# Ordering the Pool engine's setup writes (distance iota, constants, the constant rows of the key operand) in a hand-synchronised fused attention and FP4 FFN kernel

A Trainium2 kernel in raw Bass, reviewed for correctness before it was run.

## The reference

~~~python
import numpy as np
import jax
import jax.numpy as jnp
def _softmax(x, axis=-1):
    return jax.nn.softmax(x, axis=axis)
def _gelu(x):
    return jax.nn.gelu(x, approximate=True)
def _silu(x):
    return jax.nn.silu(x)
def _sigmoid(x):
    return jax.nn.sigmoid(x)
def _layernorm(x, axis=-1, eps=1e-05):
    m = jnp.mean(x, axis=axis, keepdims=True)
    v = jnp.var(x, axis=axis, keepdims=True)
    return (x - m) / jnp.sqrt(v + eps)
def _scatter_add(tgt, idx, src, axis=0):
    return tgt.at[idx].add(src)
def _segment_sum(src, seg, n):
    return jax.ops.segment_sum(src, seg, n)
kernel_name = 'mk_prb_d1_jaxref_r8_c27448'
def setup_inputs(seed: int=0):
    np.random.seed(seed)
    _w = jnp.asarray
    def _L0_attn_setup():
        import jax, jax.numpy as jnp
        import numpy as np
        EMBED_DIM = 128
        NUM_HEADS = 16
        HEAD_DIM = EMBED_DIM // NUM_HEADS
        ALPHA = 1.0
        def _power_law_mask(seq_len, dtype):
            pos = jnp.arange(seq_len)
            delta = pos[None, :] - pos[:, None]
            log_d = jnp.log(jnp.maximum(delta, 0).astype(jnp.float32) + 1.0)
            mask = jnp.where(delta > 0, (-ALPHA * log_d).astype(dtype), jnp.zeros((), dtype))
            mask = jnp.where(delta < 0, jnp.asarray(-jnp.inf, dtype), mask)
            return mask
        key = jax.random.key(seed)
        k1, k2, k3 = jax.random.split(key, 3)
        B, S, D = (2, 256, EMBED_DIM)
        hidden_states = jax.random.normal(k1, (B, S, D), dtype=jnp.float32)
        w_attn = jax.random.normal(k2, (D, 3 * D), dtype=jnp.float32) * D ** (-0.5)
        b_attn = jnp.zeros((3 * D,), dtype=jnp.float32)
        w_proj = jax.random.normal(k3, (D, D), dtype=jnp.float32) * D ** (-0.5)
        b_proj = jnp.zeros((D,), dtype=jnp.float32)
        return {'hidden_states': hidden_states, 'w_attn': w_attn, 'b_attn': b_attn, 'w_proj': w_proj, 'b_proj': b_proj}
    _L0_attn_in = _L0_attn_setup()
    def _L0_ffn_setup():
        import jax, jax.numpy as jnp
        import numpy as np
        BLOCK = 16
        _GRID = jnp.array([0.0, 0.5, 1.0, 1.5, 2.0, 3.0, 4.0, 6.0], dtype=jnp.float32)
        _MID = jnp.array([0.25, 0.75, 1.25, 1.75, 2.5, 3.5, 5.0], dtype=jnp.float32)
        def fp4_quant_dequant(x):
            shape = x.shape
            xb = x.reshape(shape[:-1] + (shape[-1] // BLOCK, BLOCK))
            scale = jnp.max(jnp.abs(xb), axis=-1, keepdims=True) / 6.0
            scale = jnp.maximum(scale, jnp.float32(1e-12))
            xn = xb / scale
            idx = jnp.searchsorted(_MID, jnp.abs(xn))
            q = _GRID[idx] * jnp.sign(xn) * scale
            return q.reshape(shape)
        def fp4_linear(x, w):
            xq = fp4_quant_dequant(x)
            wq = fp4_quant_dequant(w)
            return jnp.einsum('bsk,nk->bsn', xq, wq)
        key = jax.random.key(seed)
        k1, k2, k3, k4 = jax.random.split(key, 4)
        H, I = (128, 352)
        x = jax.random.normal(k1, (4, 512, H), dtype=jnp.float32)
        w_gate = jax.random.normal(k2, (I, H), dtype=jnp.float32) * 0.02
        w_up = jax.random.normal(k3, (I, H), dtype=jnp.float32) * 0.02
        w_down = jax.random.normal(k4, (H, I), dtype=jnp.float32) * 0.02
        return {'x': x, 'w_gate': w_gate, 'w_up': w_up, 'w_down': w_down}
    _L0_ffn_in = _L0_ffn_setup()
    _d = {'L0_attn_hidden_states': _L0_attn_in['hidden_states'], 'L0_attn_w_attn': _L0_attn_in['w_attn'], 'L0_attn_b_attn': _L0_attn_in['b_attn'], 'L0_attn_w_proj': _L0_attn_in['w_proj'], 'L0_attn_b_proj': _L0_attn_in['b_proj'], 'L0_ffn_w_gate': _L0_ffn_in['w_gate'], 'L0_ffn_w_up': _L0_ffn_in['w_up'], 'L0_ffn_w_down': _L0_ffn_in['w_down']}
    _x0 = _d['L0_attn_hidden_states']
    _d['L0_attn_hidden_states'] = jax.random.normal(jax.random.fold_in(jax.random.key(seed), 1), (1, 2048, 128), dtype=_x0.dtype)
    del _x0
    return _d
def reference(L0_attn_hidden_states, L0_attn_w_attn, L0_attn_b_attn, L0_attn_w_proj, L0_attn_b_proj, L0_ffn_w_gate, L0_ffn_w_up, L0_ffn_w_down):
    def _L0_attn_ref(hidden_states, w_attn, b_attn, w_proj, b_proj):
        import jax, jax.numpy as jnp
        import numpy as np
        EMBED_DIM = 128
        NUM_HEADS = 16
        HEAD_DIM = EMBED_DIM // NUM_HEADS
        ALPHA = 1.0
        def _power_law_mask(seq_len, dtype):
            pos = jnp.arange(seq_len)
            delta = pos[None, :] - pos[:, None]
            log_d = jnp.log(jnp.maximum(delta, 0).astype(jnp.float32) + 1.0)
            mask = jnp.where(delta > 0, (-ALPHA * log_d).astype(dtype), jnp.zeros((), dtype))
            mask = jnp.where(delta < 0, jnp.asarray(-jnp.inf, dtype), mask)
            return mask
        B, S, D = hidden_states.shape
        H, hd = (NUM_HEADS, HEAD_DIM)
        scaling = hd ** (-0.5)
        qkv = hidden_states @ w_attn + b_attn
        q, k, v = jnp.split(qkv, 3, axis=-1)
        q = q.reshape(B, S, H, hd).transpose(0, 2, 1, 3)
        k = k.reshape(B, S, H, hd).transpose(0, 2, 1, 3)
        v = v.reshape(B, S, H, hd).transpose(0, 2, 1, 3)
        scores = jnp.einsum('bhqd,bhkd->bhqk', q, k) * scaling
        scores = scores + _power_law_mask(S, scores.dtype)[None, None]
        attn = jax.nn.softmax(scores, axis=-1)
        out = jnp.einsum('bhqk,bhkd->bhqd', attn, v)
        out = out.transpose(0, 2, 1, 3).reshape(B, S, D)
        out = out @ w_proj + b_proj
        return out
    def _L0_ffn_ref(x, w_gate, w_up, w_down):
        import jax, jax.numpy as jnp
        import numpy as np
        BLOCK = 16
        _GRID = jnp.array([0.0, 0.5, 1.0, 1.5, 2.0, 3.0, 4.0, 6.0], dtype=jnp.float32)
        _MID = jnp.array([0.25, 0.75, 1.25, 1.75, 2.5, 3.5, 5.0], dtype=jnp.float32)
        def fp4_quant_dequant(x):
            shape = x.shape
            xb = x.reshape(shape[:-1] + (shape[-1] // BLOCK, BLOCK))
            scale = jnp.max(jnp.abs(xb), axis=-1, keepdims=True) / 6.0
            scale = jnp.maximum(scale, jnp.float32(1e-12))
            xn = xb / scale
            idx = jnp.searchsorted(_MID, jnp.abs(xn))
            q = _GRID[idx] * jnp.sign(xn) * scale
            return q.reshape(shape)
        def fp4_linear(x, w):
            xq = fp4_quant_dequant(x)
            wq = fp4_quant_dequant(w)
            return jnp.einsum('bsk,nk->bsn', xq, wq)
        gate = fp4_linear(x, w_gate)
        y = fp4_linear(x, w_up)
        h = jax.nn.silu(gate) * y
        return fp4_linear(h, w_down)
    x = L0_attn_hidden_states
    xn = _layernorm(x, axis=-1)
    x = x + _L0_attn_ref(xn, L0_attn_w_attn, L0_attn_b_attn, L0_attn_w_proj, L0_attn_b_proj) + _L0_ffn_ref(xn, L0_ffn_w_gate, L0_ffn_w_up, L0_ffn_w_down)
    return x
_drawn_inputs = setup_inputs
def setup_inputs(seed=0):
    import zlib
    import numpy as np
    out = dict(_drawn_inputs(seed))
    spreads = {'L0_attn_b_attn': (0.0, 0.1), 'L0_attn_b_proj': (0.0, 0.1)}
    factors = {'L0_ffn_w_gate': 5.728, 'L0_ffn_w_up': 5.454, 'L0_ffn_w_down': 5.471}
    for name, (base, spread) in spreads.items():
        noise = np.random.default_rng([zlib.crc32(name.encode()), seed]).standard_normal(out[name].shape)
        drawn = base * np.exp(spread * noise) if base else spread * noise
        out[name] = jnp.asarray(drawn.astype(out[name].dtype))
    for name, factor in factors.items():
        out[name] = (out[name] * factor).astype(out[name].dtype)
    return out
~~~

## The kernel before

This version failed with a data race:

~~~text
RaceCondition: Serialization hazard (Pool instruction with Q7 core 4 writing SBUF partitions 64-79 then Pool instruction with Q7 core 0 writing SBUF partitions 64-79): the earlier instruction is Pool instruction #20 and engine Pool is only synchronized with Pool instructions through #12 when the current instruction issues; two Q7 cores both reading, or both writing, the same 16 SBUF partitions at the same time can corrupt data and hang the Pool engine (seen on trn2 hardware). Make the Pool engine wait for the earlier instruction's completion before it issues the current one.
Earlier instruction:
I-271 :  PL Iota out=[dt.int32@ring_set:[[8192, 128], [1, 2048]]] pattern=[[-1, 2048]] base=1921 channel_multiplier=1  update:S[iota_ready]++1
Current instruction:
I-272 :  PL Memset out=[dt.float32@kop_set+1048576:[[16384, 11], [1, 16384]]] mode=Const constant=1065369599  update:S[ones_rows]++1
~~~

~~~python
from contextlib import ExitStack
import concourse.bass as bass
from concourse import mybir
F32 = mybir.dt.float32
BF16 = mybir.dt.bfloat16
I32 = mybir.dt.int32
ALU = mybir.AluOpType
ACT = mybir.ActivationFunctionType
AX_X = mybir.AxisListType.X
P = 128
S, D = 2048, 128
NT = S // P
NH = 16
HD = D // NH
SCALE = float(HD) ** -0.5
GQ = 512
NG = S // GQ
TPG = GQ // P
NQ = NH // 4
PARTS = 3
ROWS = PARTS * PARTS * HD
ROWS_M = ROWS + PARTS
F = 352
BLK = 16
FCH = [(0, 128), (128, 128), (256, 96)]
XW = S + 6 * P + F
NB = XW // BLK
VC = HD + 1
RING = 4
NEG = -1e30
EPS = 1e-5
BELOW_TIE = 1.0 - 3 * 2.0 ** -23
EXPONENT = 0x7F800000
ROUND = 1.5 * 2.0 ** 22
LEAD_STEPS = 5
DVE_SHARE = (1, 4)
def on_vector(n):
    num, den = DVE_SHARE
    return (n + 1) * num // den != n * num // den
def plan():
    units = [(g, hq) for g in range(NG) for hq in range(NQ)]
    steps = [(u, b) for u, (g, _) in enumerate(units) for b in reversed(range(TPG * g, NT))]
    maxes = []
    for u, (g, hq) in enumerate(units):
        for a in range(TPG):
            for j in range(4):
                for c in range(g, NG):
                    work = TPG - a if c == g else TPG
                    maxes.append((("max", u, a, j, c), work))
        maxes.append((("rows", u), 0))
    step_work = [4 * min(b - TPG * units[u][0] + 1, TPG) for u, b in steps]
    unit0 = sum(w for (u, b), w in zip(steps, step_work) if u == 0)
    lead = unit0 + LEAD_STEPS * 16
    order, done, ahead = [], 0, 0
    i = 0
    while ahead < lead:
        order.append(maxes[i][0])
        ahead += maxes[i][1]
        i += 1
    late = []
    for n in range(len(steps) + 4):
        if n < len(steps):
            order.append(("st",) + steps[n])
            done += step_work[n]
            while i < len(maxes) and ahead < done + lead:
                order.append(maxes[i][0])
                ahead += maxes[i][1]
                i += 1
        if 1 <= n <= len(steps):
            order.append(("weigh",) + steps[n - 1])
        for at, item in list(late):
            if at <= n:
                order.append(item)
                late.remove((at, item))
        if 2 <= n <= len(steps) + 1:
            u, b = steps[n - 2]
            order.append(("pv", u, b))
            if b == TPG * units[u][0]:
                late.append((n + 1, ("close", u)))
                if units[u][1] == NQ - 1:
                    late.append((n + 2, ("project", units[u][0])))
    order += [item for _, item in late]
    return units, steps, order
def build(nc, x, w_attn, b_attn, w_proj, b_proj, w_gate, w_up, w_down, out):
    units, steps, order = plan()
    max_items = [o for o in order if o[0] == "max"]
    max_no = {o: n for n, o in enumerate(max_items)}
    step_no = {s: n for n, s in enumerate(steps)}
    work_items = [o for o in order if o[0] in ("max", "rows")]
    work_no = {o: n for n, o in enumerate(work_items)}
    last_max = {u: max(max_no[o] for o in max_items if o[1] == u) for u in range(len(units))}
    pair_vec = [on_vector(n) for n in range(2 * len(steps))]
    def weighed(n, vec):
        return sum(1 for v in pair_vec[:n] if v == vec)
    def parts_of(u):
        g, hq = units[u]
        return g, hq, len(range(g, NG))
    with ExitStack() as ctx:
        def sb(name, shape, dt):
            return ctx.enter_context(nc.sbuf_tensor(name, shape, dt))
        def sem(name):
            return ctx.enter_context(nc.semaphore(name))
        psum = ctx.enter_context(nc.psum_tensor("psum", [P, 8, 512], F32))
        xin = sb("xin", [P, NT, D], F32)
        xw = sb("xw", [P, XW], F32)
        ring = sb("ring", [P, 2 * RING, 2, GQ], F32)
        ring_flat = ring[:].rearrange("p a b c -> p (a b c)")
        qv = ring_flat[:, 0:XW]
        qc = ring_flat[:, XW:2 * XW]
        xqT = ring_flat[:, XW:XW + S]
        kop = sb("kop", [P, NH, S], BF16)
        qop = sb("qop", [P, 2, NH, GQ], BF16)
        ffn = qop[:, 1, :, :].rearrange("p a b -> p (a b)").bitcast(F32)
        fbuf = ffn[:, 0:8 * F].rearrange("p (s k f) -> p s k f", s=2, k=4)
        dist = sb("dist", [P, S], F32)
        disti = ring_flat[:, 0:S].bitcast(I32)
        vaug = sb("vaug", [P, NT, VC * NH + 32 - VC], F32)
        attT = sb("attT", [P, NQ, GQ], F32)
        xnT = attT[:].rearrange("p a b -> p (a b)")
        osb = sb("osb", [P, 2, GQ], F32)
        hT = sb("hT", [P, 2, 3, P], F32)
        rz = hT[:].rearrange("p a b c -> p (a b c)")[:, 0:GQ]
        wa = sb("wa", [P, 3 * D], F32)
        wp = sb("wp", [P, NQ, D], F32)
        wgT = sb("wgT", [P, F], F32)
        wuT = sb("wuT", [P, F], F32)
        wdT = sb("wdT", [P, 3, D], F32)
        bqk = sb("bqk", [P, 2], F32)
        brow = sb("brow", [1, 2 * D], F32)
        ones = sb("ones", [1, P], F32)
        identf = sb("identf", [P, P], F32)
        identb = sb("identb", [P, P], BF16)
        tri_q = sb("tri_q", [P, P], BF16)
        tri_k = sb("tri_k", [P, P], BF16)
        sel = sb("sel", [P, P], F32)
        st1 = sb("st1", [P, 6, NT], F32)
        amax = sb("amax", [P, NB], F32)
        sc = sb("sc", [P, NB], F32)
        famax = sb("famax", [P, 2, F // BLK], F32)
        fsc = sb("fsc", [P, 2, F // BLK], F32)
        qf = osb
        qr = ring_flat[:, 2 * XW:2 * XW + 2 * GQ].rearrange("p (t n) -> p t n", t=2)
        qpart = sb("qpart", [P, 2, PARTS, GQ], BF16)
        mxp = sb("mxp", [P, 2, TPG * 4, NG], F32)
        mneg = sb("mneg", [P, 2, TPG, 4], F32)
        mres = sb("mres", [P, 2, 2, TPG, 4], F32)
        mpart = sb("mpart", [P, 2, TPG, PARTS, 4], BF16)
        mrow = sb("mrow", [4 * PARTS, 2, GQ], BF16)
        parts_dram = nc.dram_tensor("parts_dram", [2, PARTS, P, S], BF16, kind="Internal").ap()
        x_loaded = sem("x_loaded")
        w_loaded = sem("w_loaded")
        zeroed = sem("zeroed")
        pool_seq = sem("pool_seq")
        consts_ready = sem("consts_ready")
        iota_ready = sem("iota_ready")
        vec_seq = sem("vec_seq")
        var_ready = sem("var_ready")
        std_ready = sem("std_ready")
        xn_ready = sem("xn_ready")
        xnT_psum = sem("xnT_psum")
        xnT_ready = sem("xnT_ready")
        qkv_psum = sem("qkv_psum")
        qk_f32 = sem("qk_f32")
        part1_ready = sem("part1_ready")
        rest1_ready = sem("rest1_ready")
        part2_ready = sem("part2_ready")
        part3_ready = sem("part3_ready")
        v_ready = sem("v_ready")
        parts_stored = [sem(f"parts_stored{i}") for i in range(2)]
        kop_loaded = [sem(f"kop_loaded{c}") for c in range(NG)]
        qop_loaded = [sem(f"qop_loaded{c}") for c in range(NG)]
        ones_rows = sem("ones_rows")
        round_ready = sem("round_ready")
        wq_ready = sem("wq_ready")
        xq_ready = sem("xq_ready")
        xqT_psum = sem("xqT_psum")
        xqT_ready = sem("xqT_ready")
        wT_psum = sem("wT_psum")
        wT_ready = sem("wT_ready")
        gu_psum = sem("gu_psum")
        eg_ready = sem("eg_ready")
        gu_used = sem("gu_used")
        fround_ready = sem("fround_ready")
        hq_seq = sem("hq_seq")
        hq_ready = sem("hq_ready")
        hT_psum = sem("hT_psum")
        hT_ready = sem("hT_ready")
        down_psum = sem("down_psum")
        down_used = sem("down_used")
        act_seq = sem("act_seq")
        scores_psum = sem("scores_psum")
        max_used = sem("max_used")
        mparts_ready = sem("mparts_ready")
        mT_psum = sem("mT_psum")
        mT_ready = sem("mT_ready")
        mrow_loaded = [sem(f"mrow_loaded{i}") for i in range(2)]
        st_psum = sem("st_psum")
        exp_done = sem("exp_done")
        weighed_vec = sem("weighed_vec")
        weighed_pool = sem("weighed_pool")
        pv_done = sem("pv_done")
        o_ready = sem("o_ready")
        z_psum = sem("z_psum")
        att_ready = sem("att_ready")
        proj_psum = sem("proj_psum")
        fin_ready = sem("fin_ready")
        stored = sem("stored")
        block = ctx.enter_context(nc.Block())
        def work_bank(n):
            return 4 + n % 2
        def out_bank(u):
            return 6 + u % 2
        x_t = x[0].rearrange("(t p) d -> p t d", p=P)
        out_t = out[0].rearrange("(t p) d -> p t d", p=P)
        N_W = 13
        def load_qop(sp, g):
            cols = slice(GQ * g, GQ * (g + 1))
            sp.wait_ge(parts_stored[0], 16 * (g + 1))
            for i in range(PARTS):
                for j in range(PARTS):
                    r = HD * (PARTS * i + j)
                    sp.dma_start(qop[r:r + HD, g % 2, :, :],
                                 parts_dram[0, i, :, cols].rearrange("(h d) n -> d h n", d=HD)
                                 ).then_inc(qop_loaded[g], 16)
        def weigh(eng, ops, u, b, vec, signal):
            g = units[u][0]
            d = b - TPG * g
            n = P * min(d + 1, TPG)
            s = step_no[(u, b)]
            x0 = S - P - P * d
            for pr in range(2):
                k = 2 * s + pr
                if pair_vec[k] != vec:
                    continue
                eng.wait_ge(exp_done, k + 1)
                slot = ring[:, k % (2 * RING), :, 0:n]
                w = dist[:, x0:x0 + n].rearrange("p (o n) -> p o n", o=1).to_broadcast([P, 2, n])
                ops.tensor_tensor(slot, slot, w, ALU.mult).then_inc(signal, 1)
        @block.sync
        def _(sp):
            for c in range(NG):
                sp.dma_start(xin[:, TPG * c:TPG * (c + 1), :], x_t[:, TPG * c:TPG * (c + 1), :]).then_inc(x_loaded, 16)
            sp.dma_start(wa[:], w_attn).then_inc(w_loaded, 16)
            sp.dma_start(bqk[:], b_attn[0:2 * D].rearrange("(t p) -> p t", p=P),
                         allow_slow_non_contiguous=True).then_inc(w_loaded, 16)
            sp.dma_start(brow[:, 0:D], b_attn[2 * D:3 * D].rearrange("(a n) -> a n", a=1)).then_inc(w_loaded, 16)
            sp.dma_start(brow[:, D:2 * D], b_proj.rearrange("(a n) -> a n", a=1)).then_inc(w_loaded, 16)
            sp.wait_ge(zeroed, 2)
            for m, w in enumerate((w_gate, w_up)):
                o = S + 3 * P * m
                sp.dma_start(xw[:, o:o + 2 * P].rearrange("p (t k) -> p t k", t=2),
                             w[0:2 * P, :].rearrange("(t p) k -> p t k", p=P)).then_inc(w_loaded, 16)
                sp.dma_start(xw[0:F - 2 * P, o + 2 * P:o + 3 * P], w[2 * P:F, :]).then_inc(w_loaded, 16)
            sp.dma_start(xw[:, S + 6 * P:XW], w_down).then_inc(w_loaded, 16)
            for j in range(4):
                sp.dma_start(wp[32 * j:32 * j + HD, :, :],
                             w_proj.rearrange("(q j d) n -> j d q n", j=4, d=HD)[j]).then_inc(w_loaded, 16)
            for c in range(NG):
                cols = slice(GQ * c, GQ * (c + 1))
                for t in range(2):
                    n = 2 * c + t
                    sp.wait_ge(part3_ready, n + 1)
                    sp.dma_start(parts_dram[t, :, :, cols].rearrange("i p n -> p i n"),
                                 qpart[:, t]).then_inc(parts_stored[t], 16)
                sp.wait_ge(parts_stored[1], 16 * (c + 1))
                if c == 0:
                    sp.wait_ge(ones_rows, 1)
                for i in range(PARTS):
                    for j in range(PARTS):
                        r = HD * (PARTS * i + j)
                        sp.dma_start(kop[r:r + HD, :, cols],
                                     parts_dram[1, j, :, cols].rearrange("(h d) n -> d h n", d=HD)
                                     ).then_inc(kop_loaded[c], 16)
                if c == 0:
                    load_qop(sp, 0)
            sp.wait_ge(parts_stored[0], 16 * NG)
            sp.wait_ge(hT_psum, NT)
            load_qop(sp, 1)
            for o in order:
                if o[0] == "rows":
                    u = o[1]
                    g, hq, _ = parts_of(u)
                    sp.wait_ge(mT_ready, u + 1)
                    for i in range(PARTS):
                        sp.dma_start(qop[ROWS + i:ROWS + i + 1, g % 2, 4 * hq:4 * hq + 4, :],
                                     mrow[4 * i:4 * i + 4, u % 2, :]).then_inc(mrow_loaded[u % 2], 16)
                if o[0] == "st" and o[2] == TPG * units[o[1]][0] and units[o[1]][1] == NQ - 1:
                    g = units[o[1]][0]
                    if g + 2 < NG:
                        sp.wait_ge(st_psum, 2 * (step_no[(o[1], o[2])] + 1))
                        load_qop(sp, g + 2)
                if o[0] == "project":
                    g = o[1]
                    sp.wait_ge(fin_ready, g + 1)
                    sp.dma_start(out_t[:, TPG * g:TPG * (g + 1), :],
                                 xin[:, TPG * g:TPG * (g + 1), :]).then_inc(stored, 16)
            sp.wait_ge(stored, 16 * NG)
        @block.gpsimd
        def _(pool):
            g_ = nc.gpsimd
            g_.memset(xw[:, S:S + 6 * P], 0.0).then_inc(zeroed, 1)
            g_.memset(wp[:], 0.0).then_inc(zeroed, 1)
            g_.memset(ones[:], 1.0).then_inc(pool_seq, 1)
            g_.memset(identf[:], 0.0).then_inc(pool_seq, 1)
            g_.memset(identb[:], 0.0).then_inc(pool_seq, 1)
            g_.memset(tri_q[:], 0.0).then_inc(pool_seq, 1)
            g_.memset(tri_k[:], 0.0).then_inc(pool_seq, 1)
            g_.memset(sel[:], 0.0).then_inc(pool_seq, 1)
            pool.wait_ge(pool_seq, 6)
            for m in (identf, identb):
                g_.affine_select(out=m[:], in_=m[:], compare_op=ALU.not_equal, fill=1.0, base=0,
                                 pattern=[[-1, P]], channel_multiplier=1).then_inc(consts_ready, 1)
            g_.affine_select(out=tri_q[:], in_=tri_q[:], compare_op=ALU.is_ge, fill=NEG, base=0,
                             pattern=[[1, P]], channel_multiplier=-1).then_inc(consts_ready, 1)
            g_.affine_select(out=tri_k[:], in_=tri_k[:], compare_op=ALU.is_ge, fill=NEG, base=0,
                             pattern=[[-1, P]], channel_multiplier=1).then_inc(consts_ready, 1)
            g_.affine_select(out=sel[:].rearrange("p (j d) -> p j d", j=4), in_=sel[:].rearrange("p (j d) -> p j d", j=4),
                             compare_op=ALU.not_equal, fill=1.0, base=-HD,
                             pattern=[[-32, 4], [0, 32]], channel_multiplier=1).then_inc(consts_ready, 1)
            g_.memset(vaug[:].rearrange("p a b -> p (a b)"), 1.0).then_inc(consts_ready, 1)
            g_.iota(disti, pattern=[[-1, S]], base=S - P + 1, channel_multiplier=1).then_inc(iota_ready, 1)
            ones_bits = kop[64:ROWS_M, :, :].rearrange("p a b -> p (a b)").bitcast(F32)
            g_.memset(ones_bits, 1.00195305347442626953125).then_inc(ones_rows, 1)
            pool.wait_ge(round_ready, 1)
            w = slice(S, XW)
            wb = slice(S // BLK, NB)
            g_.tensor_tensor(qv[:, w], qv[:, w], qc[:, w], ALU.add).then_inc(pool_seq, 1)
            pool.wait_ge(pool_seq, 7)
            g_.tensor_tensor(qv[:, w], qv[:, w], qc[:, w], ALU.subtract).then_inc(pool_seq, 1)
            pool.wait_ge(pool_seq, 8)
            g_.tensor_tensor(qv[:, w].rearrange("p (a b) -> p a b", b=BLK), qv[:, w].rearrange("p (a b) -> p a b", b=BLK),
                             sc[:, wb].rearrange("p (a o) -> p a o", o=1).to_broadcast([P, NB - S // BLK, BLK]),
                             ALU.mult).then_inc(wq_ready, 1)
            for t in range(NT):
                s = t % 2
                pool.wait_ge(fround_ready, t + 1)
                g_.tensor_tensor(fbuf[:, s, 2], fbuf[:, s, 2], fbuf[:, s, 3], ALU.add).then_inc(hq_seq, 1)
                pool.wait_ge(hq_seq, 2 * t + 1)
                g_.tensor_tensor(fbuf[:, s, 2], fbuf[:, s, 2], fbuf[:, s, 3], ALU.subtract).then_inc(hq_seq, 1)
                pool.wait_ge(hq_seq, 2 * t + 2)
                g_.tensor_tensor(fbuf[:, s, 2].rearrange("p (a b) -> p a b", b=BLK),
                                 fbuf[:, s, 2].rearrange("p (a b) -> p a b", b=BLK),
                                 fsc[:, s].rearrange("p (a o) -> p a o", o=1).to_broadcast([P, F // BLK, BLK]),
                                 ALU.mult).then_inc(hq_ready, 1)
            for o in order:
                if o[0] == "weigh":
                    weigh(pool, g_, o[1], o[2], False, weighed_pool)
        @block.scalar
        def _(act):
            a_ = nc.scalar
            act.wait_ge(var_ready, 1)
            a_.activation(st1[:, 3], st1[:, 2], ACT.Sqrt).then_inc(std_ready, 1)
            for c in range(NG):
                act.wait_ge(xnT_psum, c + 1)
                a_.activation(xnT[:, GQ * c:GQ * (c + 1)], psum[:, c, :], ACT.Identity).then_inc(xnT_ready, 1)
            act.wait_ge(w_loaded, 16 * N_W)
            for c in range(NG):
                for t in range(2):
                    n = 2 * c + t
                    act.wait_ge(qkv_psum, 3 * c + t + 1)
                    if c >= 1:
                        act.wait_ge(part3_ready, n - 1)
                    a_.activation(qf[:, t], psum[:, 4 + t, :], ACT.Identity, bias=bqk[:, t:t + 1]).then_inc(qk_f32, 1)
                    act.wait_ge(qk_f32, n + 1)
                    if c >= 1:
                        act.wait_ge(parts_stored[t], 16 * c)
                    a_.activation(qpart[:, t, 0], qf[:, t], ACT.Identity).then_inc(part1_ready, 1)
                    act.wait_ge(rest1_ready, n + 1)
                    a_.activation(qpart[:, t, 1], qr[:, t], ACT.Identity).then_inc(part2_ready, 1)
                act.wait_ge(qkv_psum, 3 * c + 3)
                act.wait_ge(consts_ready, 6)
                for a in range(TPG):
                    ins = a_.activation(
                        vaug[:, TPG * c + a, 0:VC * NH].rearrange("p (h e) -> p h e", e=VC)[:, :, 0:HD],
                        psum[:, 6, P * a:P * (a + 1)].rearrange("p (h d) -> p h d", d=HD), ACT.Identity)
                ins.then_inc(v_ready, 1)
            act.wait_ge(wT_psum, 3)
            a_.activation(wgT[:], psum[:, 7, 0:F], ACT.Identity).then_inc(wT_ready, 1)
            a_.activation(wuT[:], psum[:, 4, 0:F], ACT.Identity).then_inc(wT_ready, 1)
            for m, (_, k) in enumerate(FCH):
                ins = a_.activation(wdT[0:k, m], psum[0:k, 5, P * m:P * (m + 1)], ACT.Identity)
                ins.then_inc(wT_ready, 1)
            for c in range(NG):
                act.wait_ge(xqT_psum, c + 1)
                a_.activation(xqT[:, GQ * c:GQ * (c + 1)], psum[:, c, :], ACT.Identity).then_inc(xqT_ready, 1)
            for t in range(NT + 1):
                if t < NT:
                    act.wait_ge(gu_psum, t + 1)
                    if t >= 2:
                        act.wait_ge(fround_ready, t - 1)
                    a_.activation(fbuf[:, t % 2, 0], psum[:, 2 * (t % 2), 0:F], ACT.Exp, scale=-1.0).then_inc(eg_ready, 1)
                if t >= 1:
                    q = t - 1
                    act.wait_ge(hT_psum, q + 1)
                    if q >= 2:
                        act.wait_ge(down_psum, q - 1)
                    for m, (_, k) in enumerate(FCH):
                        ins = a_.activation(hT[0:k, q % 2, m], psum[0:k, 4 + q % 2, P * m:P * (m + 1)], ACT.Identity)
                    ins.then_inc(hT_ready, 1)
            for o in order:
                if o[0] == "st":
                    _, u, b = o
                    s = step_no[(u, b)]
                    n = P * min(b - TPG * units[u][0] + 1, TPG)
                    for pr in range(2):
                        k = 2 * s + pr
                        act.wait_ge(st_psum, k + 1)
                        if s >= RING:
                            act.wait_ge(pv_done, s - RING + 1)
                        a_.activation(ring[:, k % (2 * RING), :, 0:n], psum[:, 2 * pr:2 * pr + 2, 0:n],
                                      ACT.Exp, scale=SCALE).then_inc(exp_done, 1)
                if o[0] == "rows":
                    u = o[1]
                    act.wait_ge(mT_psum, u + 1)
                    if u >= 2:
                        act.wait_ge(mrow_loaded[u % 2], 16 * PARTS * (u // 2))
                    w = work_no[o]
                    a_.activation(mrow[:, u % 2, :], psum[0:4 * PARTS, work_bank(w), 0:GQ // 2].bitcast(BF16),
                                  ACT.Identity).then_inc(mT_ready, 1)
                if o[0] == "close":
                    u = o[1]
                    act.wait_ge(pv_done, step_no[(u, TPG * units[u][0])] + 1)
                    if u >= 2:
                        act.wait_ge(att_ready, u - 1)
                    a_.activation(osb[:, u % 2], psum[:, out_bank(u), :], ACT.Identity).then_inc(o_ready, 1)
        @block.vector
        def _(vec):
            v_ = nc.vector
            count = [0]
            def seq(ins):
                count[0] += 1
                ins.then_inc(vec_seq, 1)
                vec.wait_ge(vec_seq, count[0])
            def spread(ap, n, k):
                return ap.rearrange("p (a o) -> p a o", o=1).to_broadcast([P, n, k])
            xn = xw[:, 0:S].rearrange("p (t d) -> p t d", d=D)
            sq = ring_flat[:, S:2 * S].rearrange("p (t d) -> p t d", d=D)
            vec.wait_ge(x_loaded, 16 * NG)
            seq(v_.tensor_reduce(st1[:, 0], xin[:], AX_X, ALU.add))
            seq(v_.tensor_scalar(st1[:, 1], st1[:, 0], 1.0 / D, None, ALU.mult))
            seq(v_.tensor_tensor(xn, xin[:], spread(st1[:, 1], NT, D), ALU.subtract))
            seq(v_.tensor_tensor(sq, xn, xn, ALU.mult))
            seq(v_.tensor_reduce(st1[:, 0], sq, AX_X, ALU.add))
            v_.tensor_scalar(st1[:, 2], st1[:, 0], 1.0 / D, EPS, ALU.mult, ALU.add).then_inc(var_ready, 1)
            vec.wait_ge(std_ready, 1)
            seq(v_.reciprocal(st1[:, 4], st1[:, 3]))
            seq(v_.tensor_tensor(st1[:, 4], st1[:, 4], st1[:, 2], ALU.mult))
            seq(v_.tensor_tensor(st1[:, 5], st1[:, 4], st1[:, 3], ALU.add))
            seq(v_.tensor_scalar(st1[:, 4], st1[:, 5], 0.5, None, ALU.mult))
            seq(v_.reciprocal(st1[:, 5], st1[:, 4]))
            v_.tensor_tensor(xn, xn, spread(st1[:, 5], NT, D), ALU.mult).then_inc(xn_ready, 1)
            vec.wait_ge(iota_ready, 1)
            seq(v_.tensor_copy(dist[:], disti))
            seq(v_.tensor_scalar(dist[:], dist[:], 1.0, None, ALU.max))
            seq(v_.reciprocal(dist[:], dist[:]))
            vec.wait_ge(w_loaded, 16 * N_W)
            vec.wait_ge(xn_ready, 1)
            blocks = xw[:].rearrange("p (a b) -> p a b", b=BLK)
            seq(v_.tensor_reduce(amax[:], blocks, AX_X, ALU.max, apply_absolute_value=True))
            seq(v_.tensor_scalar(sc[:], amax[:], 1.0 / 6.0, 1e-12, ALU.mult, ALU.max))
            seq(v_.reciprocal(amax[:], sc[:]))
            seq(v_.scalar_tensor_tensor(out=qv.rearrange("p (a b) -> p a b", b=BLK), in0=blocks, scalar=BELOW_TIE,
                                        in1=spread(amax[:], NB, BLK), op0=ALU.mult, op1=ALU.mult))
            seq(v_.tensor_scalar(qc.bitcast(I32), qv.bitcast(I32), EXPONENT, None, ALU.bitwise_and))
            seq(v_.tensor_scalar(qc, qc, 1.0, ROUND, ALU.max, ALU.mult))
            v_.memset(mxp[:].rearrange("p a b c -> p (a b c)"), NEG).then_inc(round_ready, 1)
            xs = slice(0, S)
            seq(v_.tensor_tensor(qv[:, xs], qv[:, xs], qc[:, xs], ALU.add))
            seq(v_.tensor_tensor(qv[:, xs], qv[:, xs], qc[:, xs], ALU.subtract))
            v_.tensor_tensor(qv[:, xs].rearrange("p (a b) -> p a b", b=BLK), qv[:, xs].rearrange("p (a b) -> p a b", b=BLK),
                             spread(sc[:, 0:S // BLK], S // BLK, BLK), ALU.mult).then_inc(xq_ready, 1)
            for n in range(2 * NG):
                t = n % 2
                vec.wait_ge(part1_ready, n + 1)
                v_.tensor_tensor(qr[:, t], qf[:, t], qpart[:, t, 0], ALU.subtract).then_inc(rest1_ready, 1)
                vec.wait_ge(part2_ready, n + 1)
                v_.tensor_tensor(qpart[:, t, 2], qr[:, t], qpart[:, t, 1], ALU.subtract).then_inc(part3_ready, 1)
            fb = F // BLK
            for t in range(NT + 2):
                if t < NT:
                    s = t % 2
                    e, h, v, c = (fbuf[:, s, i] for i in range(4))
                    vec.wait_ge(eg_ready, t + 1)
                    seq(v_.tensor_scalar(e, e, 1.0, None, ALU.add))
                    seq(v_.reciprocal(e, e))
                    seq(v_.tensor_tensor(h, psum[:, 2 * s, 0:F], e, ALU.mult))
                    count[0] += 1
                    v_.tensor_tensor(h, h, psum[:, 2 * s + 1, 0:F], ALU.mult).then_inc(gu_used, 1)
                    count[0] -= 1
                    vec.wait_ge(gu_used, t + 1)
                    hb = h.rearrange("p (a b) -> p a b", b=BLK)
                    if t >= 2:
                        vec.wait_ge(hT_psum, t - 1)
                    seq(v_.tensor_reduce(famax[:, s], hb, AX_X, ALU.max, apply_absolute_value=True))
                    seq(v_.tensor_scalar(fsc[:, s], famax[:, s], 1.0 / 6.0, 1e-12, ALU.mult, ALU.max))
                    seq(v_.reciprocal(famax[:, s], fsc[:, s]))
                    seq(v_.scalar_tensor_tensor(out=v.rearrange("p (a b) -> p a b", b=BLK), in0=hb, scalar=BELOW_TIE,
                                                in1=spread(famax[:, s], fb, BLK), op0=ALU.mult, op1=ALU.mult))
                    seq(v_.tensor_scalar(c.bitcast(I32), v.bitcast(I32), EXPONENT, None, ALU.bitwise_and))
                    v_.tensor_scalar(c, c, 1.0, ROUND, ALU.max, ALU.mult).then_inc(fround_ready, 1)
                if t >= 2:
                    q = t - 2
                    vec.wait_ge(down_psum, q + 1)
                    v_.tensor_tensor(xin[:, q], psum[:, 6 + q % 2, 0:D], xin[:, q], ALU.add).then_inc(down_used, 1)
            for o in order:
                if o[0] == "max":
                    _, u, a, j, c = o
                    g = units[u][0]
                    m = max_no[o]
                    n = GQ - P * a if c == g else GQ
                    vec.wait_ge(scores_psum, m + 1)
                    v_.tensor_reduce(mxp[:, u % 2, 4 * a + j, c - g:c - g + 1], psum[:, work_bank(work_no[o]), 0:n],
                                     AX_X, ALU.max).then_inc(max_used, 1)
                if o[0] == "rows":
                    u = o[1]
                    s = u % 2
                    g, hq, nc_ = parts_of(u)
                    vec.wait_ge(max_used, last_max[u] + 1)
                    flat = mneg[:, s].rearrange("p a j -> p (a j)")
                    seq(v_.tensor_reduce(flat, mxp[:, s, :, 0:nc_], AX_X, ALU.max, negate=True))
                    if u >= 2:
                        vec.wait_ge(mT_psum, u - 1)
                    seq(v_.tensor_copy(mpart[:, s, :, 0], mneg[:, s]))
                    seq(v_.tensor_tensor(mres[:, s, 0], mneg[:, s], mpart[:, s, :, 0], ALU.subtract))
                    seq(v_.tensor_copy(mpart[:, s, :, 1], mres[:, s, 0]))
                    v_.tensor_tensor(mpart[:, s, :, 2], mres[:, s, 0], mpart[:, s, :, 1],
                                     ALU.subtract).then_inc(mparts_ready, 1)
                if o[0] == "weigh":
                    weigh(vec, v_, o[1], o[2], True, weighed_vec)
                if o[0] == "close":
                    u = o[1]
                    g, hq, _ = parts_of(u)
                    vec.wait_ge(z_psum, u + 1)
                    if g >= 1 and hq == 0:
                        vec.wait_ge(proj_psum, g)
                    seq(v_.reciprocal(rz, psum[:, out_bank(u), :]))
                    v_.tensor_tensor(attT[:, hq], osb[:, u % 2], rz, ALU.mult).then_inc(att_ready, 1)
                if o[0] == "project":
                    g = o[1]
                    res = xin[:, TPG * g:TPG * (g + 1), :]
                    vec.wait_ge(proj_psum, g + 1)
                    v_.tensor_tensor(res, psum[:, out_bank(4 * g + 3), :].rearrange("p (t d) -> p t d", d=D), res,
                                     ALU.add).then_inc(fin_ready, 1)
        @block.tensor
        def _(pe):
            mm = nc.tensor.matmul
            pe.wait_ge(consts_ready, 6)
            pe.wait_ge(xn_ready, 1)
            for t in range(NT):
                ins = nc.tensor.transpose(psum[:, t // TPG, P * (t % TPG):P * (t % TPG + 1)],
                                          xw[:, P * t:P * (t + 1)], identf[:])
                if t % TPG == TPG - 1:
                    ins.then_inc(xnT_psum, 1)
            pe.wait_ge(w_loaded, 16 * N_W)
            for c in range(NG):
                pe.wait_ge(xnT_ready, c + 1)
                for t in range(2):
                    if c >= 1:
                        pe.wait_ge(qk_f32, 2 * (c - 1) + t + 1)
                    mm(psum[:, 4 + t, :], wa[:, D * t:D * (t + 1)], xnT[:, GQ * c:GQ * (c + 1)],
                       start=True, stop=True).then_inc(qkv_psum, 1)
                if c >= 1:
                    pe.wait_ge(v_ready, c)
                for a in range(TPG):
                    o = psum[:, 6, P * a:P * (a + 1)]
                    mm(o, xnT[:, GQ * c + P * a:GQ * c + P * (a + 1)], wa[:, 2 * D:3 * D], start=True, stop=False)
                    ins = mm(o, ones[:], brow[:, 0:D], start=False, stop=True)
                ins.then_inc(qkv_psum, 1)
            pe.wait_ge(wq_ready, 1)
            pe.wait_ge(qk_f32, 2 * NG)
            for m, bank in ((0, 7), (1, 4)):
                for i, (o, k) in enumerate(FCH):
                    c0 = S + 3 * P * m + P * i
                    ins = nc.tensor.transpose(psum[:, bank, o:o + k], qv[0:k, c0:c0 + P], identf[0:k, 0:k])
                ins.then_inc(wT_psum, 1)
            for i, (o, k) in enumerate(FCH):
                c0 = S + 6 * P + o
                ins = nc.tensor.transpose(psum[0:k, 5, P * i:P * (i + 1)], qv[:, c0:c0 + k], identf[:])
            ins.then_inc(wT_psum, 1)
            pe.wait_ge(xq_ready, 1)
            pe.wait_ge(xnT_ready, NG)
            for t in range(NT):
                ins = nc.tensor.transpose(psum[:, t // TPG, P * (t % TPG):P * (t % TPG + 1)],
                                          qv[:, P * t:P * (t + 1)], identf[:])
                if t % TPG == TPG - 1:
                    ins.then_inc(xqT_psum, 1)
            pe.wait_ge(wT_ready, 3)
            pe.wait_ge(xqT_ready, NG)
            def gate_up(t):
                if t >= 2:
                    pe.wait_ge(gu_used, t - 1)
                b = 2 * (t % 2)
                mm(psum[:, b, 0:F], xqT[:, P * t:P * (t + 1)], wgT[:], start=True, stop=True)
                mm(psum[:, b + 1, 0:F], xqT[:, P * t:P * (t + 1)], wuT[:], start=True, stop=True).then_inc(gu_psum, 1)
            def hidden_transposed(t):
                pe.wait_ge(hq_ready, t + 1)
                if t >= 2:
                    pe.wait_ge(hT_ready, t - 1)
                for i, (o, k) in enumerate(FCH):
                    ins = nc.tensor.transpose(psum[0:k, 4 + t % 2, P * i:P * (i + 1)],
                                              fbuf[:, t % 2, 2, o:o + k], identf[:])
                ins.then_inc(hT_psum, 1)
            def down(t):
                pe.wait_ge(hT_ready, t + 1)
                if t >= 2:
                    pe.wait_ge(down_used, t - 1)
                elif t == 0:
                    pe.wait_ge(v_ready, NG)
                o = psum[:, 6 + t % 2, 0:D]
                for i, (_, k) in enumerate(FCH):
                    mm(o, hT[0:k, t % 2, i], wdT[0:k, i], start=(i == 0), stop=False)
                mm(o, ones[:], brow[:, D:2 * D], start=False, stop=True).then_inc(down_psum, 1)
            gate_up(0)
            gate_up(1)
            for t in range(NT):
                hidden_transposed(t)
                if t + 2 < NT:
                    gate_up(t + 2)
                down(t)
            def work_free(n):
                if n < 2:
                    pe.wait_ge(hT_ready, NT)
                    return
                prev = work_items[n - 2]
                if prev[0] == "max":
                    pe.wait_ge(max_used, max_no[prev] + 1)
                else:
                    pe.wait_ge(mT_ready, prev[1] + 1)
            seen_k = [False] * NG
            seen_q = [False] * NG
            for o in order:
                if o[0] == "max":
                    _, u, a, j, c = o
                    g, hq, _ = parts_of(u)
                    h = 4 * hq + j
                    if not seen_q[g]:
                        seen_q[g] = True
                        pe.wait_ge(qop_loaded[g], 16 * 9)
                    if not seen_k[c]:
                        seen_k[c] = True
                        pe.wait_ge(kop_loaded[c], 16 * 9)
                    w = work_no[o]
                    work_free(w)
                    k0 = P * (TPG * g + a) if c == g else GQ * c
                    n = GQ * (c + 1) - k0
                    ins = mm(psum[:, work_bank(w), 0:n], qop[0:ROWS, g % 2, h, P * a:P * (a + 1)],
                             kop[0:ROWS, h, k0:k0 + n], start=True, stop=(c != g))
                    if c == g:
                        ins = mm(psum[:, work_bank(w), 0:P], identb[:], tri_q[:], start=False, stop=True)
                    ins.then_inc(scores_psum, 1)
                if o[0] == "rows":
                    u = o[1]
                    w = work_no[o]
                    work_free(w)
                    pe.wait_ge(mparts_ready, u + 1)
                    rows = psum[0:4 * PARTS, work_bank(w), 0:GQ // 2].bitcast(BF16)
                    for a in range(TPG):
                        ins = nc.tensor.transpose(rows[:, P * a:P * (a + 1)],
                                                  mpart[:, u % 2, a].rearrange("p i j -> p (i j)"), identb[:])
                    ins.then_inc(mT_psum, 1)
                if o[0] == "st":
                    _, u, b = o
                    g, hq, _ = parts_of(u)
                    s = step_no[(u, b)]
                    d = b - TPG * g
                    n = P * min(d + 1, TPG)
                    if b == NT - 1:
                        pe.wait_ge(mrow_loaded[u % 2], 16 * PARTS * (u // 2 + 1))
                    if s == 0:
                        pe.wait_ge(gu_used, NT)
                    for pr in range(2):
                        if s >= 1:
                            pe.wait_ge(exp_done, 2 * (s - 1) + pr + 1)
                        for jj in range(2):
                            h = 4 * hq + 2 * pr + jj
                            ins = mm(psum[:, 2 * pr + jj, 0:n], kop[0:ROWS_M, h, P * b:P * (b + 1)],
                                     qop[0:ROWS_M, g % 2, h, 0:n], start=True, stop=(d >= TPG))
                            if d < TPG:
                                ins = mm(psum[:, 2 * pr + jj, P * d:P * (d + 1)], identb[:], tri_k[:],
                                         start=False, stop=True)
                        ins.then_inc(st_psum, 1)
                if o[0] == "pv":
                    _, u, b = o
                    g, hq, _ = parts_of(u)
                    s = step_no[(u, b)]
                    n = P * min(b - TPG * g + 1, TPG)
                    pe.wait_ge(weighed_vec, weighed(2 * s + 2, True))
                    pe.wait_ge(weighed_pool, weighed(2 * s + 2, False))
                    if b == NT - 1:
                        if u < 2:
                            pe.wait_ge(down_used, NT)
                        else:
                            pe.wait_ge(att_ready, u - 1)
                        if u % 4 == 1 and u >= 5:
                            pe.wait_ge(fin_ready, g)
                    for j in range(4):
                        h = 4 * hq + j
                        ins = mm(psum[32 * j:32 * j + 32, out_bank(u), 0:n], vaug[:, b, VC * h:VC * h + 32],
                                 ring[:, (2 * s + j // 2) % (2 * RING), j % 2, 0:n],
                                 start=(b == NT - 1), stop=(b == TPG * g))
                    ins.then_inc(pv_done, 1)
                if o[0] == "close":
                    u = o[1]
                    pe.wait_ge(o_ready, u + 1)
                    mm(psum[:, out_bank(u), :], sel[:], osb[:, u % 2], start=True, stop=True).then_inc(z_psum, 1)
                if o[0] == "project":
                    g = o[1]
                    pe.wait_ge(att_ready, 4 * g + 4)
                    for a in range(TPG):
                        for q in range(NQ):
                            ins = mm(psum[:, out_bank(4 * g + 3), P * a:P * (a + 1)], attT[:, q, P * a:P * (a + 1)],
                                     wp[:, q], start=(q == 0), stop=(q == NQ - 1))
                    ins.then_inc(proj_psum, 1)
_INS = ['L0_attn_hidden_states', 'L0_attn_w_attn', 'L0_attn_b_attn', 'L0_attn_w_proj', 'L0_attn_b_proj',
        'L0_ffn_w_gate', 'L0_ffn_w_up', 'L0_ffn_w_down']
_OUTS = [((1, S, D), 'float32')]
def kernel(**inputs):
    import numpy as _np
    import concourse.bacc as _bacc
    from concourse import mybir as _mybir
    from concourse.bass_utils import run_bass_kernel_spmd as _run
    nc = _bacc.Bacc("TRN2", target_bir_lowering=False, num_devices=1)
    arrays, args = {}, []
    for name in _INS:
        a = _np.ascontiguousarray(inputs[name])
        arrays[f"in_{name}_dram"] = a
        args.append(nc.dram_tensor(f"in_{name}_dram", a.shape, _mybir.dt.from_np(a.dtype), kind="ExternalInput").ap())
    for i, (shape, dtype) in enumerate(_OUTS):
        dt = _mybir.dt.from_np(_np.dtype(dtype))
        args.append(nc.dram_tensor(f"out_{i}_dram", shape, dt, kind="ExternalOutput").ap())
    build(nc, *args)
    r = _run(nc, [arrays], core_ids=[0])
    got = tuple(r.results[0][f"out_{i}_dram"] for i in range(len(_OUTS)))
    return got[0]
~~~

## The change

The kernel computes layernorm, power-law-masked 16-head attention and an FP4-quantised gated FFN in one program. Query and key are split into three bf16 parts, and three extra operand rows carry the negated row maximum against constant rows in `kop`. This revision makes the Pool engine wait for the iota and the constants before it fills the constant rows, which start at partition 64, and wait for that fill before it goes on. No two Q7 cores then write the same partitions at once.

~~~diff
--- before.py
+++ after.py
@@ -319,9 +319,12 @@
                              pattern=[[-32, 4], [0, 32]], channel_multiplier=1).then_inc(consts_ready, 1)
             g_.memset(vaug[:].rearrange("p a b -> p (a b)"), 1.0).then_inc(consts_ready, 1)
             g_.iota(disti, pattern=[[-1, S]], base=S - P + 1, channel_multiplier=1).then_inc(iota_ready, 1)
             ones_bits = kop[64:ROWS_M, :, :].rearrange("p a b -> p (a b)").bitcast(F32)
+            pool.wait_ge(iota_ready, 1)
+            pool.wait_ge(consts_ready, 6)
             g_.memset(ones_bits, 1.00195305347442626953125).then_inc(ones_rows, 1)
+            pool.wait_ge(ones_rows, 1)
             pool.wait_ge(round_ready, 1)
             w = slice(S, XW)
             wb = slice(S // BLK, NB)
             g_.tensor_tensor(qv[:, w], qv[:, w], qc[:, w], ALU.add).then_inc(pool_seq, 1)
~~~

## The check

The check is the build for the chip, then a run in the instruction-level simulator with its race detector on. The run must end, and the outputs must be finite and agree with the reference within bounds. The ways it can end:

A. it passes
B. a data race: two accesses to the same memory (SBUF, PSUM or DRAM) that nothing orders, a PSUM bank conflict among them
C. a semaphore race: a wait that different increments can meet, or an increment or clear that is not ordered with a wait and can change what the wait sees
D. deadlock or hang: instructions wait on each other for ever, whether the build finds the cycle, the simulator stops, or the run times out
E. NaN or inf turns up in an output or on the way
F. wrong values: finite, but they differ from the reference by more than the check allows
G. a read of memory that was never written or still holds another tile's data, or an access out of bounds
H. the build refuses the kernel: no space, an operand or instruction that the hardware rules do not allow, or a check of the builder such as low-precision accumulation
I. the chip stops the program with an error

## The review, before the run

**The reported race.** The earlier Iota is Pool #20, and Pool was synchronised through #12, the last memset covered by `pool.wait_ge(pool_seq, 6)`. The fill starts at partition 64, so core 0 serves partitions that core 4 served before. `pool.wait_ge(iota_ready, 1)` now covers #20. `consts_ready` reaches 6 from five affine selects and the `vaug` memset. `pool.wait_ge(ones_rows, 1)` orders the fill before later full-width Pool work. All three waits are met by earlier Pool instructions, so they cannot deadlock. Every other Pool operand starts at partition 0.

**Semaphore counts.**
- `w_loaded`: 4 + 4 + 1 + 4 = 13 DMAs, equal to `N_W`.
- `kop_loaded` and `qop_loaded`: nine DMAs each, waited at 16*9.
- `parts_stored` and `mrow_loaded`: the DMAs of a later chunk or unit on either are issued only after ACT has waited for those of the earlier ones, so counts cannot mix.

**Aliased buffers.**
- `disti`, `qv`, `qc`, `xqT` and `qr` share `ring`. Their last readers precede the first exp through PE order and `st_psum`.
- `fbuf` lies in `qop[:, 1]`; `sp.wait_ge(hT_psum, NT)` precedes `load_qop(sp, 1)`.
- `rz` over `hT`, `attT` over `xnT` and `osb` over `qf` are also ordered.
- Ring slots: exp at step s waits `pv_done >= s-3`, which covers step s-4.

**PSUM.**
- Banks 0-3 are guarded by `xnT_ready`, `gu_used` and `exp_done`.
- Work banks 4/5 are guarded by `max_used` or `mT_ready` of item n-2.
- Banks 6/7 are guarded by `down_used`, `att_ready` and `fin_ready`.
- A `pv` group starts at b = 15 with all 512 columns, and each head group has its own quadrant.

**Schedule.** Unit 0 has 232 units of max work and the lead is 312, so `rows` of a unit precedes its first `st`. `load_qop(g + 2)` is placed before the first max that needs it. No cycle was found.

**Indices.** Before its clamp and reciprocal, `dist` evaluates to 1 + key - query for `x0 = S - P - P*d`. `vaug` is 167 wide and the last slice ends at 135 + 32. `sel` picks row 32j+8, the weight sum.

**Least trusted place: the value of the constant rows.** `kop` is bf16, but the fill goes through a `bitcast(F32)` view with `1.00195305347442626953125`. Two packed bf16 ones need 0x3F803F80, which is 1 + 16256/2^23 = 1.0019378662. The tool message prints the actual constant, 1065369599. That is 1065353216 + 16383, or 0x3F803FFF.

The high half 0x3F80 is 1.0. The low half 0x3FFF is 1 + 127/128 = 1.9921875, and it lands on even key columns. The DMAs overwrite only rows 0 to 71, so rows 72 to 74 keep this pattern.

The `st` matmul reads `kop[0:ROWS_M, ...]` against the three parts of -max. Odd keys get score - max, and even keys get score - 1.992*max. Even keys are therefore scaled by exp(-0.992 * SCALE * max) relative to odd keys.

The factor differs between even and odd keys of one query, so dividing by the weight sum cannot remove it. Scaled scores have a standard deviation near 1, so a row maximum of 3 to 4 multiplies half the keys by about 0.02 to 0.05. For even queries that includes the query's own key, which has the largest distance weight.

The attention term should move by an amount comparable to itself, a few tenths against outputs of order one. The max pass reads `kop[0:ROWS]` only, so the maximum itself is right.

Nothing overflows. A negative max gives a bounded positive exponent, and every row keeps a positive weight sum, so the output stays finite. The new waits do not touch the constant. The earlier run stopped at issue of this memset, before its value could matter.

Chances: A 4%, B 6%, C 2%, D 2%, E 1%, F 82%, G 1%, H 1%, I 1%.

Forecast: F

## The result

The version gave wrong values.

~~~text
output 0 (1, 2048, 128): relative error 7.492e-02 (under 2e-2 is asked for); farthest at (0, 2004, 103): -2.9387950897216797 for -1.7038452625274658
~~~

## The repair

A later version passed the same check. Against the failing version:

~~~diff
--- before.py
+++ after.py
@@ -322,7 +322,7 @@
             ones_bits = kop[64:ROWS_M, :, :].rearrange("p a b -> p (a b)").bitcast(F32)
             pool.wait_ge(iota_ready, 1)
             pool.wait_ge(consts_ready, 6)
-            g_.memset(ones_bits, 1.00195305347442626953125).then_inc(ones_rows, 1)
+            g_.memset(ones_bits, 1.0019378662109375).then_inc(ones_rows, 1)
             pool.wait_ge(ones_rows, 1)
             pool.wait_ge(round_ready, 1)
             w = slice(S, XW)
~~~

## Why

**The fault.** The three constant rows of the key operand do not hold bf16 ones. These two lines write them:

`ones_bits = kop[64:ROWS_M, :, :].rearrange("p a b -> p (a b)").bitcast(F32)`
`g_.memset(ones_bits, 1.00195305347442626953125).then_inc(ones_rows, 1)`

`kop` is bf16, so each fp32 word of the fill is two neighbouring key columns. Two packed ones need the word 0x3F803F80, whose fp32 value is 1 + 16256/2^23 = 1.0019378662109375.

The literal lies about 16383.4 steps of 2^-23 above 1, and rounds to 16383. The race report on the version before prints that constant for the same line: `Memset out=[dt.float32@kop_set+1048576:[[16384, 11], [1, 16384]]] mode=Const constant=1065369599`. That is 1065353216 + 16383, or 0x3F803FFF. The high half is bf16 1.0. The low half, 0x3FFF, is 1 + 127/128 = 1.9921875. With the low half first in memory it falls on the even keys.

**From the constant to the output.**
1. The fill covers partitions 64 to 74. The `kop` loads overwrite rows up to 71, since the largest `r` is 64 and each load has `HD` = 8 rows. Rows 72 to 74 keep the pattern.
2. `mrow` puts the three bf16 parts of minus the row maximum into rows 72 to 74 of `qop`.
3. The `st` matmul contracts `kop[0:ROWS_M, h, P * b:P * (b + 1)]` with `qop[0:ROWS_M, g % 2, h, 0:n]`. Odd keys get score − max. Even keys get score − 1.9921875·max.
4. After `ACT.Exp, scale=SCALE`, even keys carry an extra factor exp(−0.9921875·SCALE·max).

A factor common to all keys of a query would cancel in the division by the weight sum. This one differs between even and odd keys, so it stays. The values remain finite, and the run ends with `relative error 7.492e-02 (under 2e-2 is asked for)`.

The farthest element is at query 2004. That query attends only keys 2004 to 2047, because smaller keys are masked. Its own key is even and has the largest distance weight, 1. The place fits the mechanism, though one element alone would not prove it.

**The repair.** It changes one line, the literal, to `1.0019378662109375`. That is exactly 0x3F803F80, so both halves are 1.0 and every key gets score − max. This is a cure. The repaired version passed the same check and differs from the failing one in nothing else.

**Lines with nothing to do with it.** The waits on `iota_ready`, `consts_ready` and `ones_rows` answer the earlier Pool hazard and stay in the repair. They order the fill and do not affect what it writes. The wrong literal was already in the version before, whose run ended in the race report, so its values were never compared.

**Not settled.** The race report on the version before asks for a wait on the Iota; no run shows whether the other two added waits are needed. How the check forms its relative error is not shown, so 7.492e-02 cannot be derived from the key factor. Which half falls on the even keys rests on the usual byte order. Either order gives wrong weights.

## On a chip

By the code, the chip should give wrong values too: the fill stores a fixed bit pattern and the matmul reads those bytes as bf16, whatever the timing, so this is no objection of the checker alone. This rests on the code and on the constant printed in the tool message; no chip run is shown.

## The review in hindsight

The review was right, and named both the line and the mechanism. The deciding step was to take the constant from the old race report instead of trusting the decimal literal: "That is 1065353216 + 16383, or 0x3F803FFF", then to split the word into two bf16 halves and compare it with the word needed, 0x3F803F80. It then followed rows 72 to 74 into the `st` matmul and checked whether the softmax division cancels the error: "The factor differs between even and odd keys of one query, so dividing by the weight sum cannot remove it." It also singled out even queries, and the farthest element is at query 2004.

The weak spot is the size. "The attention term should move by an amount comparable to itself, a few tenths against outputs of order one" was not worked out over the number of keys a query attends. The tool reports 7.492e-02 overall, about 3.7 times the 2e-2 bound. Its measure is not shown, so the two figures cannot be compared exactly.

## What to carry to other kernels

When a buffer is filled through a view of another dtype, convert the literal to its bit pattern and decode each element as its readers will see it. A decimal that looks close to the right one can be a different word: here 1.001953 against 1.001938 turned every second bf16 one into 1.99. When a change only adds waits to cure a race, check the values written by the lines it orders as well, because the earlier run stopped before any output was compared. For a softmax shift, ask whether an error is common to all keys that a query attends, as the normalisation does not cancel one that differs between them.
